# Token-to-slot matmuls and their accumulation moved one turn later in the projection pipeline, with a new order in the last turns

A Trainium2 kernel in raw Bass, reviewed for correctness before it was run.

## The reference

~~~python
import numpy as np
import jax
import jax.numpy as jnp
def _softmax(x, axis=-1):
    return jax.nn.softmax(x, axis=axis)
def _gelu(x):
    return jax.nn.gelu(x, approximate=True)
def _silu(x):
    return jax.nn.silu(x)
def _sigmoid(x):
    return jax.nn.sigmoid(x)
def _layernorm(x, axis=-1, eps=1e-05):
    m = jnp.mean(x, axis=axis, keepdims=True)
    v = jnp.var(x, axis=axis, keepdims=True)
    return (x - m) / jnp.sqrt(v + eps)
def _scatter_add(tgt, idx, src, axis=0):
    return tgt.at[idx].add(src)
def _segment_sum(src, seg, n):
    return jax.ops.segment_sum(src, seg, n)
kernel_name = 'mk_prb_d1_jaxref_r4_87b623'
def setup_inputs(seed: int=0):
    np.random.seed(seed)
    _w = jnp.asarray
    def _L0_attn_setup():
        import jax, jax.numpy as jnp
        import numpy as np
        D_MODEL = 256
        N_HEADS = 16
        D_K = D_MODEL // N_HEADS
        SEQ = 1024
        BATCH = 2
        LOCAL_WINDOW = 128
        SCALE = 1.0 / float(np.sqrt(D_K))
        INIT = 1.0 / float(np.sqrt(D_MODEL))
        def _local_mask(seq_len: int) -> jnp.ndarray:
            i = jnp.arange(seq_len)[:, None]
            j = jnp.arange(seq_len)[None, :]
            return (j <= i) & (j >= i - LOCAL_WINDOW)
        key = jax.random.key(seed)
        ks = jax.random.split(key, 9)
        mk = lambda k: jax.random.normal(k, (D_MODEL, D_MODEL), dtype=jnp.float32) * INIT
        return {'x': jax.random.normal(ks[0], (BATCH, SEQ, D_MODEL), dtype=jnp.float32), 'Wq': mk(ks[1]), 'bq': jnp.zeros((D_MODEL,), jnp.float32), 'Wk': mk(ks[2]), 'bk': jnp.zeros((D_MODEL,), jnp.float32), 'Wv': mk(ks[3]), 'bv': jnp.zeros((D_MODEL,), jnp.float32), 'Wo': mk(ks[4]), 'bo': jnp.zeros((D_MODEL,), jnp.float32)}
    _L0_attn_in = _L0_attn_setup()
    def _L0_ffn_setup():
        import jax, jax.numpy as jnp
        import numpy as np
        E = 8
        H = 256
        M = 512
        K = 2
        SE = 1
        BSZ, SEQ = (2, 256)
        W_SCALE = 0.02
        key = jax.random.key(seed)
        ks = jax.random.split(key, 9)
        return {'x': jax.random.normal(ks[0], (BSZ, SEQ, H), jnp.float32), 'gate_w': jax.random.normal(ks[1], (E, H), jnp.float32) * W_SCALE, 'beta': jnp.zeros((E,), jnp.float32), 'gate_proj_w': jax.random.normal(ks[2], (E, H, M), jnp.float32) * W_SCALE, 'up_proj_w': jax.random.normal(ks[3], (E, H, M), jnp.float32) * W_SCALE, 'down_proj_w': jax.random.normal(ks[4], (E, M, H), jnp.float32) * W_SCALE, 'shared_gate_w': jax.random.normal(ks[5], (SE, H, M), jnp.float32) * W_SCALE, 'shared_up_w': jax.random.normal(ks[6], (SE, H, M), jnp.float32) * W_SCALE, 'shared_down_w': jax.random.normal(ks[7], (SE, M, H), jnp.float32) * W_SCALE}
    _L0_ffn_in = _L0_ffn_setup()
    _d = {'L0_attn_x': _L0_attn_in['x'], 'L0_attn_Wq': _L0_attn_in['Wq'], 'L0_attn_bq': _L0_attn_in['bq'], 'L0_attn_Wk': _L0_attn_in['Wk'], 'L0_attn_bk': _L0_attn_in['bk'], 'L0_attn_Wv': _L0_attn_in['Wv'], 'L0_attn_bv': _L0_attn_in['bv'], 'L0_attn_Wo': _L0_attn_in['Wo'], 'L0_attn_bo': _L0_attn_in['bo'], 'L0_ffn_gate_w': _L0_ffn_in['gate_w'], 'L0_ffn_beta': _L0_ffn_in['beta'], 'L0_ffn_gate_proj_w': _L0_ffn_in['gate_proj_w'], 'L0_ffn_up_proj_w': _L0_ffn_in['up_proj_w'], 'L0_ffn_down_proj_w': _L0_ffn_in['down_proj_w'], 'L0_ffn_shared_gate_w': _L0_ffn_in['shared_gate_w'], 'L0_ffn_shared_up_w': _L0_ffn_in['shared_up_w'], 'L0_ffn_shared_down_w': _L0_ffn_in['shared_down_w']}
    _x0 = _d['L0_attn_x']
    _d['L0_attn_x'] = jax.random.normal(jax.random.fold_in(jax.random.key(seed), 1), (16, 512, 256), dtype=_x0.dtype)
    del _x0
    return _d
def reference(L0_attn_x, L0_attn_Wq, L0_attn_bq, L0_attn_Wk, L0_attn_bk, L0_attn_Wv, L0_attn_bv, L0_attn_Wo, L0_attn_bo, L0_ffn_gate_w, L0_ffn_beta, L0_ffn_gate_proj_w, L0_ffn_up_proj_w, L0_ffn_down_proj_w, L0_ffn_shared_gate_w, L0_ffn_shared_up_w, L0_ffn_shared_down_w):
    def _L0_attn_ref(x, Wq, bq, Wk, bk, Wv, bv, Wo, bo):
        import jax, jax.numpy as jnp
        import numpy as np
        D_MODEL = 256
        N_HEADS = 16
        D_K = D_MODEL // N_HEADS
        SEQ = 1024
        BATCH = 2
        LOCAL_WINDOW = 128
        SCALE = 1.0 / float(np.sqrt(D_K))
        INIT = 1.0 / float(np.sqrt(D_MODEL))
        def _local_mask(seq_len: int) -> jnp.ndarray:
            i = jnp.arange(seq_len)[:, None]
            j = jnp.arange(seq_len)[None, :]
            return (j <= i) & (j >= i - LOCAL_WINDOW)
        B, S, _ = x.shape
        q = (x @ Wq.T + bq).reshape(B, S, N_HEADS, D_K)
        k = (x @ Wk.T + bk).reshape(B, S, N_HEADS, D_K)
        v = (x @ Wv.T + bv).reshape(B, S, N_HEADS, D_K)
        scores = jnp.einsum('bqhd,bkhd->bhqk', q, k) * SCALE
        mask = _local_mask(S)[None, None]
        scores = jnp.where(mask, scores, jnp.float32(-10000.0))
        attn = jax.nn.softmax(scores, axis=-1) + jnp.float32(1e-09)
        ctx = jnp.einsum('bhqk,bkhd->bqhd', attn, v).reshape(B, S, D_MODEL)
        return ctx @ Wo.T + bo
    def _L0_ffn_ref(x, gate_w, beta, gate_proj_w, up_proj_w, down_proj_w, shared_gate_w, shared_up_w, shared_down_w):
        import jax, jax.numpy as jnp
        import numpy as np
        E = 8
        H = 256
        M = 512
        K = 2
        SE = 1
        BSZ, SEQ = (2, 256)
        W_SCALE = 0.02
        B0, S0, H0 = x.shape
        xt = x.reshape(-1, H0)
        B = xt.shape[0]
        logits = xt @ gate_w.T
        _, idx = jax.lax.top_k(logits + beta, K)
        probs = jax.nn.sigmoid(jnp.take_along_axis(logits, idx, axis=-1))
        c = jnp.zeros((B, E), xt.dtype).at[jnp.arange(B)[:, None], idx].add(probs)
        g = jnp.einsum('bh,ehm->bem', xt, gate_proj_w)
        u = jnp.einsum('bh,ehm->bem', xt, up_proj_w)
        h = jax.nn.silu(g) * u
        eo = jnp.einsum('bem,emh->beh', h, down_proj_w)
        combined = jnp.einsum('beh,be->bh', eo, c)
        sg = jnp.einsum('bh,ehm->bem', xt, shared_gate_w)
        su = jnp.einsum('bh,ehm->bem', xt, shared_up_w)
        sh = jax.nn.silu(sg) * su
        shared_out = jnp.einsum('bem,emh->beh', sh, shared_down_w).sum(axis=1)
        return (combined + shared_out).reshape(B0, S0, H0)
    x = L0_attn_x
    xn = _layernorm(x, axis=-1)
    x = x + _L0_attn_ref(xn, L0_attn_Wq, L0_attn_bq, L0_attn_Wk, L0_attn_bk, L0_attn_Wv, L0_attn_bv, L0_attn_Wo, L0_attn_bo) + _L0_ffn_ref(xn, L0_ffn_gate_w, L0_ffn_beta, L0_ffn_gate_proj_w, L0_ffn_up_proj_w, L0_ffn_down_proj_w, L0_ffn_shared_gate_w, L0_ffn_shared_up_w, L0_ffn_shared_down_w)
    return x
_drawn_inputs = setup_inputs
def setup_inputs(seed=0):
    import zlib
    import numpy as np
    out = dict(_drawn_inputs(seed))
    spreads = {'L0_attn_bq': (0.0, 0.507),
     'L0_attn_bk': (0.0, 2.0),
     'L0_attn_bv': (0.0, 0.1),
     'L0_attn_bo': (0.0, 0.1),
     'L0_ffn_beta': (0.0, 0.654)}
    factors = {'L0_ffn_gate_w': 3.443,
     'L0_ffn_gate_proj_w': 2.948,
     'L0_ffn_up_proj_w': 2.922,
     'L0_ffn_down_proj_w': 2.916,
     'L0_ffn_shared_gate_w': 2.991,
     'L0_ffn_shared_up_w': 2.944,
     'L0_ffn_shared_down_w': 2.956}
    for name, (base, spread) in spreads.items():
        noise = np.random.default_rng([zlib.crc32(name.encode()), seed]).standard_normal(out[name].shape)
        drawn = base * np.exp(spread * noise) if base else spread * noise
        out[name] = jnp.asarray(drawn.astype(out[name].dtype))
    for name, factor in factors.items():
        out[name] = (out[name] * factor).astype(out[name].dtype)
    return out
~~~

## The kernel before

This version passed the check below.

Parts that the change does not touch are left out, as marked.

~~~python
from contextlib import ExitStack
import concourse.bass as bass
from concourse import mybir
F32 = mybir.dt.float32
F32R = mybir.dt.float32r
BF16 = mybir.dt.bfloat16
F16 = mybir.dt.float16
U32 = mybir.dt.uint32
I32 = mybir.dt.int32
ALU = mybir.AluOpType
ACT = mybir.ActivationFunctionType
AX = mybir.AxisListType
ds = bass.ds
P = 128
PLAIN_WORDS = 20480
SPLIT_WORDS = 29696
EPS = 1e-5
ATTN_EPS = 1e-9
MASKED = -10000.0
def moe_attention_layer(nc, x, wq_t, wk_t, wv_t, wo_t, bq, bk, bv, bo, gate_t, beta,
                        gate_w, up_w, down_w, sh_gate, sh_up, sh_down, out):
    B, S, D = x.shape
    E = gate_w.shape[0]
    M = gate_w.shape[2]
    KD = D // P
    MC = M // P
    T = S // P
    NT = B * T
    H = 16
    DH = D // H
    SCALE = 1.0 / float(DH) ** 0.5
    HG = 4
    G = H // HG
    BLK = S
    NBLK = (2 * B * S + E * (BLK - 1)) // BLK
    ROWS = NBLK * BLK
    HALF = BLK // 2
    NPAIR = (2 * B * S // HALF - E) // 2
    NSOLO = (2 * B * S + E * (HALF - 1)) // HALF - 2 * NPAIR
    NRUN = NPAIR + NSOLO
    NBARE = 2 * NBLK - 2 * NPAIR - NSOLO
    NLIST = NRUN + NBARE
    xf = x.rearrange("b s d -> (b s) d")
    of = out.rearrange("b s d -> (b s) d")
    xn_d = nc.dram_tensor("xn_d", (B * S, D), F32).ap()
    y_d = nc.dram_tensor("y_d", (ROWS, D), F32).ap()
    q_d = nc.dram_tensor("q_d", (B, D, 2, S), F32).ap()
    k_d = nc.dram_tensor("k_d", (B, D, 2, S), F32).ap()
    v_d = nc.dram_tensor("v_d", (B, P, T, D + E), F32).ap()
    ctx = ExitStack()
    with ctx:
        def sb(name, shape, dt):
            return ctx.enter_context(nc.sbuf_tensor(name, shape, dt))
        def sem(name):
            return ctx.enter_context(nc.semaphore(name))
        psum = ctx.enter_context(nc.psum_tensor("psum", [P, 8, 512], F32))
        plain_arena = sb("plain_arena", [P, PLAIN_WORDS], F32)
        split_arena = sb("split_arena", [P, SPLIT_WORDS], F32R)
        def layout(arena, words):
            at = [0]
            def take(*shape):
                n = 1
                for m in shape:
                    n *= m
                assert at[0] + n <= words, (at[0] + n, words)
                view = arena[:, at[0]:at[0] + n]
                at[0] += n
                names = "abcde"[:len(shape)]
                sizes = {c: m for c, m in zip(names, shape)}
# ... lines 70 to 84 left out
        NC = NBLK * BLK // P
        order = sb("order", [P, NC], U32)
        vtot = sb("vtot", [P, B, KD], F32)
        rz_d = nc.dram_tensor("rz_d", (2, 2 * HG, S), F32).ap()
# ... lines 89 to 108 left out
        PASSES = ((0, 0), (0, 1), (1, 0))
# ... lines 110 to 116 left out
        ROW_SLOTS = 4
        FOUR = 4
        L = D + E
# ... lines 120 to 210 left out
        p_xhi = sem("p_xt_hi")
        p_xlo = sem("p_xt_lo")
        p_mm = sem("p_projected")
        p_hi = sem("p_proj_hi")
# ... lines 215 to 228 left out
        MARKED = 5
        p_om = sem("p_order_summed")
        p_or = sem("p_order_read")
        p_os = sem("p_order_steps")
        p_ord = sem("p_order_known")
# ... lines 234 to 243 left out
        LN, RT, RUN_STEPS = 9, 24, 8
        GROUPS = [(0,), (1,), (2,)] + [(b, b + 1) for b in range(3, B - 1, 2)] + [(B - 1,)]
        GROUP_OF = {b: (g, k) for g, group in enumerate(GROUPS) for k, b in enumerate(group)}
# ... lines 247 to 249 left out
        def over_turns(turn):
            for t in range(-2, B + 2):
                turn(t, t % ROW_SLOTS, t // ROW_SLOTS)
        def at(t, r, q, k):
            b = t + k
            if isinstance(b, int) and not 0 <= b < B:
# ... lines 256 to 267 left out
        def p_sync(sp):
# ... lines 269 to 286 left out
            def turn(t, r, q):
                b, u, n = at(t, r, q, 4)
                if b is not None and t >= 0:
                    sp.wait_ge(p_xnr, t + 1)
                    load(b, u)
                b, u, n = at(t, r, q, -2)
                if b is not None and b < B - 1:
                    store_qk(sp, b, u % 2)
                b, u, n = at(t, r, q, 0)
                if b is not None:
                    v = u % 2
                    sp.wait_ge(p_vb, T * b + T)
                    sp.dma_start(v_d[ds(b, 1), :, :, :].rearrange("o p a c -> p (o a c)"),
                                 p_v[:, v, :, :].rearrange("p a c -> p (a c)")).then_inc(p_vst[v], 16)
            over_turns(turn)
        def p_gpsimd(pool):
            pool.memset(eps[:, :], EPS).then_inc(s_const, 1)
            pool.memset(ident[:, :], 0.0).then_inc(s_pz, 1)
            pool.wait_ge(s_pz, 1)
            pool.affine_select(out=ident[:, :], in_=ident[:, :], compare_op=ALU.not_equal, fill=1.0,
                               base=0, pattern=[[-1, P]], channel_multiplier=1).then_inc(s_const, 1)
            pool.memset(order_f[:, :], 0.0).then_inc(s_oz, 1)
            pool.iota(steps_i[:, 0:E], [[1, E]], base=0, channel_multiplier=0).then_inc(s_iota, 1)
            pool.iota(steps_i[:, E:2 * E], [[0, E]], base=0, channel_multiplier=1).then_inc(s_iota, 1)
            pool.iota(steps_i[:, 2 * E:2 * E + NC], [[1, NC]], base=0, channel_multiplier=0).then_inc(s_iota, 1)
            pool.memset(before[:, :], 1.0).then_inc(s_pz, 1)
            pool.memset(mask[:, :], 0.0).then_inc(s_pz, 1)
            pool.memset(ones[:, :], 1.0).then_inc(s_const, 1)
            pool.wait_ge(s_pz, 3)
            pool.affine_select(out=before[:, :], in_=before[:, :], compare_op=ALU.is_gt, fill=0.0,
                               base=0, pattern=[[1, P]], channel_multiplier=-1).then_inc(s_const, 1)
            pool.affine_select(out=mask[:, 0:P], in_=mask[:, 0:P], compare_op=ALU.is_ge,
                               fill=MASKED / SCALE, base=0, pattern=[[1, P]],
                               channel_multiplier=-1).then_inc(s_const, 1)
            pool.affine_select(out=mask[:, P:2 * P], in_=mask[:, P:2 * P], compare_op=ALU.is_ge,
                               fill=MASKED / SCALE, base=0, pattern=[[-1, P]],
                               channel_multiplier=1).then_inc(s_const, 1)
            pool.wait_ge(s_steps, 1)
            ROUND = 12582912.0
            def chain(b):
                k = [0]
                def then(ins):
                    k[0] += 1
                    ins.then_inc(p_ps, 1)
                    pool.wait_ge(p_ps, 6 * b + k[0])
                return then
            for b in range(B):
                v = b % 2
                flat = slot[:, b * T:(b + 1) * T, :].rearrange("p t k -> p (t k)")
                pool.wait_ge(p_at, b + 1)
                if b >= 2:
                    pool.wait_ge(p_om, b + 1)
                    pool.wait_ge(p_ch, (2 * T - MARKED) * (b - 1))
                then = chain(b)
                then(pool.tensor_copy(slot_at[:, :], flat))
                then(pool.tensor_scalar(slot_pc[:, 1, :], slot_at[:, :], 1.0 / P, 0.5 * (1 - P) / P, ALU.mult, ALU.add))
                then(pool.tensor_scalar(slot_pc[:, 1, :], slot_pc[:, 1, :], ROUND, None, ALU.add))
                then(pool.tensor_scalar(col_at[:, v, :], slot_pc[:, 1, :], -ROUND, None, ALU.add))
                then(pool.tensor_scalar(slot_pc[:, 0, :], col_at[:, v, :], -float(P), None, ALU.mult))
                then(pool.tensor_tensor(slot_pc[:, 0, :], slot_pc[:, 0, :], slot_at[:, :], ALU.add))
                for n in range(2 * T):
                    last = pool.tensor_scalar(in_row[:, v, n, :], steps_f[:, 0:P], slot_pc[:, 0, n:n + 1], None, ALU.is_equal)
                    if n < MARKED and b < B - 1:
                        a = b % FOUR * T + n // 2
                        pool.tensor_scalar(in_col[:, v, n, :], steps_f[:, :], col_at[:, v, n:n + 1],
                                           within[:, a:a + 1], ALU.is_equal, ALU.mult)
                last.then_inc(p_oh, 1)
        def p_tensor(pe):
            def turn_rows(b, v):
                pe.wait_ge(p_xnr, b + 1)
                after(pe, p_xlo, b)
                after(pe, p_rd, b - 2)
                after(pe, p_or, b - 2)
                for c in range(KD):
                    for a in range(T):
                        last = pe.transpose(psum[:, c, a * P:(a + 1) * P],
                                            p_xn[:, v, a, c * P:(c + 1) * P], ident[:, :])
                last.then_inc(p_tr, 1)
            def queries_or_keys(b, v, k, chunks=range(KD)):
                for m in chunks:
                    pe.wait_ge(p_lo, 4 * b + 2 * k + m + 1)
                    split_products(pe, psum[:, 2 + 2 * k + m, :], [
                        (lambda part, c=c: wqk[:, part, k, c, m * P:(m + 1) * P],
                         lambda part, c=c: p_xt[:, v, part, c, :]) for c in range(KD)]).then_inc(p_mm, 1)
            def values_and_logits(b, v):
                pe.wait_ge(p_xlo, b + 1)
                for a in range(T):
                    after(pe, p_vb, T * b + a - 1)
                    out = psum[:, 6 + a % 2, 0:L]
                    split_products(pe, out, [
                        (lambda part, c=c: p_xt[:, v, part, c, a * P:(a + 1) * P],
                         lambda part, c=c: wvg[:, part, c, :]) for c in range(KD)]).then_inc(p_vm, 1)
            def prefix(b):
                pe.wait_ge(p_mb, b + 1)
                pe.wait_ge(p_xlo, min(b + 3, B) if isinstance(b, int) else b + 3)
                pe.matmul(psum[:, 0, 0:T * E], before[:, :], member[:, :, :].rearrange("p a e -> p (a e)"),
                          start=True, stop=False, skip_group_check=True)
                for a in range(T):
                    last = pe.matmul(
                        psum[:, 0, (a + 1) * E:(T + 1) * E].rearrange("p (n e) -> p n e", e=E), ones[:, :],
                        member[:, a:a + 1, :].to_broadcast([P, T - a, E]), start=False, stop=(a == T - 1),
                        skip_group_check=True)
                last.then_inc(p_pre, 1)
            def tokens_to_slots(b, v):
                pe.wait_ge(p_oh, b + 1)
                pe.wait_ge(p_ch, (2 * T - MARKED) * (b + 1))
                if b == B - 1:
                    pe.wait_ge(p_lastc, 1)
                pe.wait_ge(p_or, b + 1)
                for n in range(2 * T):
                    last = pe.matmul(psum[:, 1, 0:NC], in_row[:, v, n, :], in_col[:, v, n, :],
                                     start=(n == 0), stop=(n == 2 * T - 1))
                last.then_inc(p_om, 1)
            def rank_blocks():
                pe.wait_ge(p_hu, 1)
                pe.matmul(psum[:, 0, 64:66], before[:, :], halves_used[:, :], start=True, stop=True)
                pe.matmul(psum[:, 0, 66:68], ones[:, :], halves_used[:, :], start=True, stop=True).then_inc(p_rk, 1)
            def list_runs():
                pe.wait_ge(p_rs, RUN_STEPS)
                for n, (first, second) in enumerate(((own_f, own_f), (unit_id[:, 0:1], unit_id[:, 1:2]))):
                    at = 128 + 64 * n
                    pe.matmul(psum[0:1, 0, at:at + NLIST], first[0:NBLK, :], in_list[0:NBLK, 0:NLIST],
                              start=True, stop=False, skip_group_check=True)
                    last = pe.matmul(psum[0:1, 0, at + NPAIR:at + NLIST], second[0:NBLK, :], in_list[0:NBLK, NLIST:],
                                     start=False, stop=True, skip_group_check=True)
                last.then_inc(p_rl, 1)
            def turn(t, r, q):
                old_b, old_u, _ = at(t, r, q, -2)
                done_b, _, _ = at(t, r, q, -1)
                b, u, _ = at(t, r, q, 0)
                next_b, next_u, _ = at(t, r, q, 1)
                if t == B + 1:
                    rank_blocks()
                if old_b is not None:
                    queries_or_keys(old_b, old_u, 0)
                if next_b is not None:
                    turn_rows(next_b, next_u % 2)
                elif done_b is not None and b is None:
                    prefix(done_b)
                if t == B + 1:
                    list_runs()
                    queries_or_keys(old_b, old_u, 1, (0,))
                    tokens_to_slots(old_b, old_u % 2)
                    queries_or_keys(old_b, old_u, 1, (1,))
                    return
                if old_b is not None:
                    queries_or_keys(old_b, old_u, 1)
                if b is not None:
                    if isinstance(b, int) and b == 0:
                        pe.wait_ge(s_wlo, 3)
                    values_and_logits(b, u)
                    if done_b is not None:
                        prefix(done_b)
                if old_b is not None:
                    tokens_to_slots(old_b, old_u % 2)
            pe.sem_inc(p_om, 2)
            pe.wait_ge(s_const, 6)
            over_turns(turn)
            pe.wait_ge(p_vb, T * B)
            for m in range(KD):
                for c in range(KD):
                    last = pe.matmul(psum[:, 6, m * B:(m + 1) * B], wvg_raw[:, c, m * P:(m + 1) * P], xsum[:, c, :],
                                     start=(c == 0), stop=(c == KD - 1))
            last.then_inc(p_vs, 1)
        def p_scalar(act):
            def root(g):
                w = len(GROUPS[g]) * T
                act.wait_ge(p_ln, LN * g + 3)
                act.activation(part[:, 9, 0:w], part[:, 4, 0:w], ACT.Sqrt, bias=eps[:, 0:1]).then_inc(p_root, 1)
            def normalise(b, u, n):
                v = u % 2
                g, k = GROUP_OF[b]
                act.wait_ge(p_ln, LN * g + LN)
                after(act, p_xst[v], 16 * pairs(u, n))
                after(act, p_tr, b - 1)
                for a in range(T):
                    last = act.activation(p_xn[:, v, a, :], p_x[:, u, a, :], ACT.Identity,
                                          bias=shifted[:, g % 2, k * T + a:k * T + a + 1],
                                          scale=rstd[:, g % 2, k * T + a:k * T + a + 1])
                last.then_inc(p_xnr, 1)
                act.wait_ge(p_xnr, b + 1)
                act.dma_start(xn_d[ds(b * S, S), :].rearrange("(a p) d -> p a d", p=P),
                              p_xn[:, v, :, :]).then_inc(p_xst[v], 16)
            def rows_hi(b, u):
                act.wait_ge(p_tr, b + 1)
                for c in range(KD):
                    act.activation(p_xt[:, u, 0, c, :], psum[:, c, :], ACT.Identity,
                                   accum_out=xsum[:, c, ds(b, 1)]).then_inc(p_xhi, 1)
            def proj_hi(b, u, n, k):
                v = u % 2
                if k == 0:
                    after(act, p_qst[v], 64 * pairs(u, n))
                for m in range(KD):
                    act.wait_ge(p_mm, 4 * b + 2 * k + m + 1)
                    act.activation(p_qk[:, v, k, 0, m, :], psum[:, 2 + 2 * k + m, :], ACT.Identity,
                                   bias=bqk[:, k, m:m + 1]).then_inc(p_hi, 1)
            def mark_column(b, u, n):
                done, a = (2 * T - MARKED) * b + n - MARKED, b % FOUR * T + n // 2
                act.wait_ge(p_ps, 6 * b + 4)
                after(act, p_ch, done if b == B - 1 and n == MARKED else done - 1)
                act.activation(apart[:, n % 2, :], steps_f[:, :], ACT.Abs, bias=col_at[:, u % 2, n:n + 1], scale=-1.0
                               ).then_inc(p_ca, 1)
                act.wait_ge(p_ca, done + 1)
                after(act, p_om, b + 1)
                act.activation(in_col[:, u % 2, n, :], apart[:, n % 2, :], ACT.Relu, bias=within[:, a:a + 1],
                               scale=within_neg[:, a:a + 1]).then_inc(p_ch, 1)
            def values_out(b, u, n, tiles):
                v = u % 2
                if tiles[0] == 0:
                    after(act, p_vst[v], 16 * pairs(u, n))
                    after(act, p_at, b - 1)
                for a in tiles:
                    act.wait_ge(p_vm, T * b + a + 1)
                    act.copy(p_v[:, v, a, :], psum[:, 6 + a % 2, 0:L]).then_inc(p_vb, 1)
            def turn(t, r, q):
                now, later, next_, old = (at(t, r, q, k) for k in (0, 2, 1, -2))
                if t == B + 1:
                    for n in range(MARKED, 2 * T):
                        mark_column(old[0], old[1], n)
                if old[0] is not None:
                    if isinstance(t, int) and t == 2:
                        act.wait_ge(s_small, 64)
                    proj_hi(*old, 0)
                if begins_group(t) is not None:
                    root(begins_group(t))
                if next_[0] is not None:
                    rows_hi(next_[0], next_[1])
                if old[0] is not None:
                    proj_hi(*old, 1)
                for a in range(T):
                    if now[0] is not None:
                        values_out(*now, (a,))
                    if old[0] is not None and t < B + 1 and a > 0 and MARKED + a - 1 < 2 * T:
                        mark_column(old[0], old[1], MARKED + a - 1)
                if later[0] is not None:
                    normalise(*later)
# ... lines 523 to 530 left out
        def p_vector(dve):
# ... lines 532 to 628 left out
            def rows_lo(b, u):
                for c in range(KD):
                    dve.wait_ge(p_xhi, 2 * b + c + 1)
                    last = dve.tensor_tensor(p_xt[:, u, 1, c, :], psum[:, c, :],
                                             p_xt[:, u, 0, c, :].bitcast(F32), ALU.subtract)
                last.then_inc(p_xlo, 1)
            def proj_lo(b, u, k):
                for m in range(KD):
                    dve.wait_ge(p_hi, 4 * b + 2 * k + m + 1)
                    dve.scalar_tensor_tensor(out=p_qk[:, u % 2, k, 1, m, :], in0=psum[:, 2 + 2 * k + m, :],
                                             scalar=bqk[:, k, m:m + 1],
                                             in1=p_qk[:, u % 2, k, 0, m, :].bitcast(F32),
                                             op0=ALU.add, op1=ALU.subtract).then_inc(p_lo, 1)
            def token_places(b):
                g = b // FOUR
                here = order_f[:, :] if g == 0 else order_g[:, g - 1, :]
                dve.wait_ge(p_om, b + 3)
                dve.wait_ge(p_or, b + 1)
                if g > 0 and b % FOUR == 0:
                    dve.tensor_copy(here, psum[:, 1, 0:NC]).then_inc(p_or, 1)
                else:
                    dve.tensor_tensor(here, psum[:, 1, 0:NC], here, ALU.add).then_inc(p_or, 1)
                if g > 0 and b % FOUR == FOUR - 1:
                    dve.wait_ge(p_or, b + 2)
                    dve.tensor_scalar(order_t[:, :], here, 1.0, float(FOUR * S * g), ALU.min, ALU.mult)
                    dve.tensor_tensor(order_f[:, :], order_f[:, :], here, ALU.add).then_inc(p_os, 1)
                    dve.wait_ge(p_os, 2 * g - 1)
# ... lines 656 to 697 left out
                dve.tensor_scalar(halves_used[:, 0:1], rows_used[:, 2:3], float(HALF), None, ALU.is_gt)
                dve.tensor_scalar(halves_used[:, 1:2], rows_used[:, 2:3], 0.0, None, ALU.is_gt).then_inc(p_hu, 1)
                then(dve.tensor_tensor(own_cmp[:, :, :], own_cmp[:, :, :],
                                       turn_of[:, :].unsqueeze(1).to_broadcast([P, B + 1, E]), ALU.mult))
                then(dve.tensor_reduce(own_f[:, :], flat, AX.X, ALU.add))
                assert k[0] == 6
            def run_places():
                then, k = chain(p_rs, RUN_STEPS, 0)
                pairs_before, used_before = ranks[:, 0:1], ranks[:, 1:2]
                paired = pair_at[:, 0:1]
                dve.wait_ge(p_hu, 1)
                dve.wait_ge(p_rk, 1)
                dve.tensor_scalar(unused[:, :], halves_used[:, :], 0.0, None, ALU.is_equal)
                then(dve.tensor_copy(ranks[:, :], psum[:, 0, 64:68]))
                dve.tensor_scalar(solo_at[:, 0:1], pairs_before, float(NPAIR), -2.0, ALU.min, ALU.mult)
                dve.tensor_tensor(solo_at[:, 1:2], pairs_before, used_before, ALU.add)
                dve.scalar_tensor_tensor(out=bare_at[:, 0:1], in0=ranks[:, 2:3], scalar=-2.0 * NPAIR,
                                         in1=ranks[:, 3:4], op0=ALU.add, op1=ALU.add)
                then(dve.scalar_tensor_tensor(out=paired, in0=pairs_before, scalar=float(NPAIR),
                                              in1=halves_used[:, 0:1], op0=ALU.is_lt, op1=ALU.mult))
                dve.tensor_tensor(solo_at[:, 2:3], solo_at[:, 0:1], solo_at[:, 1:2], ALU.add)
                dve.tensor_tensor(bare_at[:, 1:2], unit_id[:, 1:2], solo_at[:, 1:2], ALU.subtract)
                for h in range(2):
                    dve.scalar_tensor_tensor(out=picked[:, h:h + 1], in0=paired, scalar=0.0,
                                             in1=halves_used[:, 1 - h:2 - h], op0=ALU.is_equal, op1=ALU.mult)
                then(dve.scalar_tensor_tensor(out=pair_at[:, 1:2], in0=pairs_before, scalar=1.0, in1=paired,
                                              op0=ALU.add, op1=ALU.mult))
                then(dve.tensor_tensor(bare_at[:, 2:3], bare_at[:, 1:2], bare_at[:, 0:1], ALU.add))
                for h in range(2):
                    dve.scalar_tensor_tensor(out=place_of[:, 0, h:h + 1], in0=solo_at[:, 2:3], scalar=float(h + 1),
                                             in1=picked[:, h:h + 1], op0=ALU.add, op1=ALU.mult)
                then(dve.tensor_tensor(bare_at[:, 3:4], bare_at[:, 2:3], unused[:, 1:2], ALU.add))
                for h in range(2):
                    last = dve.tensor_tensor(place_of[:, 1, h:h + 1], bare_at[:, 2 + h:3 + h], unused[:, 1 - h:2 - h],
                                             ALU.mult)
                then(last)
                then(dve.tensor_tensor(listed_at[:, :], place_of[:, 0, :], place_of[:, 1, :], ALU.add))
                dve.tensor_scalar(in_list[:, 0:NPAIR], steps_one[:, :], pair_at[:, 1:2], None, ALU.is_equal)
                for h in range(2):
                    at = NPAIR + h * (NSOLO + NBARE)
                    last = dve.tensor_scalar(in_list[:, at:at + NSOLO + NBARE], steps_one[:, 0:NSOLO + NBARE],
                                             listed_at[:, h:h + 1], None, ALU.is_equal)
                then(last)
                assert k[0] == RUN_STEPS
            def last_columns():
                v = (B - 1) % 2
                dve.wait_ge(p_ps, 6 * (B - 1) + 4)
                for n in range(MARKED):
                    a = (B - 1) % FOUR * T + n // 2
                    last = dve.tensor_scalar(in_col[:, v, n, :], steps_f[:, :], col_at[:, v, n:n + 1],
                                             within[:, a:a + 1], ALU.is_equal, ALU.mult)
                last.then_inc(p_lastc, 1)
            def order_known():
                dve.wait_ge(p_os, 2 * (B // FOUR - 1))
                dve.tensor_scalar(order[:, :], order_f[:, :], -1.0, 0.0, ALU.add, ALU.max).then_inc(p_ord, 1)
            def run_list():
                dve.wait_ge(p_rl, 1)
                dve.tensor_copy(sched[0:1, :, :], psum[0:1, 0, 128:256].rearrange("p (n w) -> p n w", n=2)[:, :, 0:NLIST]
                                ).then_inc(p_own, 1)
            def turn(t, r, q):
                ahead, later, next_, done, old = (at(t, r, q, k) for k in (3, 2, 1, -1, -2))
                if t <= 0:
                    statistics(*later)
                if t >= 0 and ahead[0] is not None:
                    statistics(*ahead)
                if begins_group(t) is not None:
                    variance(begins_group(t))
                if done[0] is not None:
                    choose(done[0], done[1])
                if begins_group(t) is not None:
                    inverse_root(begins_group(t))
                if isinstance(t, int) and t == -2:
                    first_state()
                    split_weights()
                if next_[0] is not None:
                    rows_lo(next_[0], next_[1])
                if isinstance(t, int) and t == B:
                    allot(done[0])
                if t == B + 1:
                    run_places()
                    last_columns()
                    run_list()
                    proj_lo(old[0], old[1], 0)
                    token_places(old[0])
                    order_known()
                    proj_lo(old[0], old[1], 1)
                    return
                if old[0] is not None:
                    proj_lo(old[0], old[1], 0)
                    proj_lo(old[0], old[1], 1)
                if done[0] is not None and not (isinstance(t, int) and t == B):
                    allot(done[0])
                if t == B:
                    block_use()
                if old[0] is not None:
                    token_places(old[0])
            dve.sem_inc(p_lo, 2 * KD)
            dve.sem_inc(p_or, 1)
            over_turns(turn)
        split_take = layout(split_arena, SPLIT_WORDS)
        split_take(2, KD, D)
        c_w = split_take(2, 2, 3, 1024)
        c_xt = split_take(2, 2, KD, S)
        c_h = split_take(2, 2, MC, S)
        b_k = split_take(G, 2, S)
        plain_take = layout(plain_arena, PLAIN_WORDS)
        c_x = plain_take(T, D)
        c_sg = plain_take(2, S)
        c_y = plain_take(2, T, D)
        c_hf = plain_take(2, S)
        c_zeros = plain_take(D)
        plain_take(3840 - D)
        c_raw = plain_take(3, 1024)
        RUNS = ((True, 0), (False, 0), (True, 1), (True, 2), (False, 1), (True, 3))
        ROUNDS = NPAIR // 4
        assert NPAIR % 4 == 0 and NSOLO == 2 * ROUNDS + 1
        b_raw = plain_take(3, 1024)
        b_w = c_w[:, 1, :, :, :]
        b_q = c_h[:, 1, :, :, :].rearrange("p a m s -> p (a m s)").rearrange("p (g c s) -> p g c s", g=G, c=2)
        b_ldw = sem("b_shared_loaded")
        b_whi = sem("b_shared_hi")
        b_wlo = sem("b_shared_lo")
        b_kz = sem("b_k_zeroed")
        b_nz = sem("b_maxima_zeroed")
        c_ldw = [sem(f"c_raw_loaded{n}") for n in range(3)]
        c_ldx = sem("c_rows_gathered")
        c_tr = sem("c_transposed")
        c_xhi = sem("c_xt_hi")
        c_xlo = sem("c_xt_lo")
        c_whi = sem("c_w_hi")
        c_wlo = sem("c_gate_up_w_lo")
        c_dlo = sem("c_down_w_lo")
        c_ix = sem("c_run_rows_staged")
        c_zero = sem("c_zero_rows_ready")
        c_bare = sem("c_unused_rows_zeroed")
        c_gu = sem("c_gate_up")
        c_silu = sem("c_silu")
        c_mul = sem("c_hidden")
        c_hhi = sem("c_hidden_hi")
        c_hlo = sem("c_hidden_lo")
        c_dn = sem("c_down")
        c_yc = sem("c_y_copied")
        c_st = [sem(f"c_y_stored{u}") for u in range(2)]
        def gate_up(pe, m, out, w, xt):
            for n in range(2):
                last = split_products(pe, out(m, n), [
                    (lambda part, c=c: w(part, n, c * M + m * P, P), lambda part, c=c: xt(part, c))
                    for c in range(KD)])
            return last
        def down(pe, m, tiles, h, w):
            for a in range(tiles):
                for k, (p, q) in enumerate(PASSES):
                    last = pe.matmul(psum[:, 6 + a // 2, (a % 2) * D:(a % 2 + 1) * D],
                                     h(p, m, a), w(q, 2, m * D, D),
                                     start=(m == 0 and k == 0 and a % 2 == 0), stop=(m == MC - 1 and k == 2),
                                     skip_group_check=True)
            return last
        def is_last(i):
# ... lines 856 to 860 left out
        def run(i, k):
            if k == len(RUNS):
                i, k = i + 1, 0
            if is_last(i):
                return len(RUNS) * ROUNDS, False, NPAIR, TILES[-1] * ROUNDS
            wide, at = RUNS[k]
            place = 4 * i + at if wide else NPAIR + 1 + 2 * i + at
            return len(RUNS) * i + k, wide, place, TILES[-1] * i + TILES[k]
        TILES = [0]
# ... lines 870 to 907 left out
        def load_qk(sp, b, g):
            hold_after(sp, b_t, 32 * b + 8 * g + 8 - 32)
            for par in range(2):
                at = 64 * par
                for k, (dram, tile) in enumerate(((q_d, b_q), (k_d, b_k))):
                    rows = dram[ds(b, 1), g * 64:(g + 1) * 64, :, :].rearrange(
                        "o (p q d) w s -> q (o d) w p s", q=2, d=DH)[par]
                    sp.dma_start(tile[at:at + 16, g, :, :].bitcast(F32), rows[:, k, :, :]).then_inc(b_ldqk[g], 16)
                    sp.dma_start(tile[at + 16:at + 48, g, :, :].bitcast(F32), rows.rearrange("d w p s -> (d w) p s")
                                 ).then_inc(b_ldqk[g], 16)
        def c_sync(sp):
# ... lines 919 to 1009 left out
        def c_tensor(pe):
# ... lines 1011 to 1019 left out
            def body(i, k):
                n, wide, _, _ = run(i, k)
                u, tiles = k % 2, (T if wide else T // 2)
                cols = tiles * P
                w = lambda part, n, at, cols: c_w[:, u, part, n, at:at + cols]
                pe.wait_ge(c_xlo, n + 1)
                pe.wait_ge(c_wlo, 2 * n + 2)
                for m in range(MC):
                    if wide:
                        pe.wait_ge(c_mul, 4 * n + m + 1)
                    elif m % 2 == 0:
                        pe.wait_ge(c_mul, 4 * n + m // 2 + 1)
                    gate_up(pe, m, lambda m, n: product(m, n, wide), w,
# ... lines 1033 to 1203 left out
        LAG_TM, LAG_M, LAG_T, LAG_SEL, LAG_V, LAG_U = 5, 6, 8, 10, 14, 15
        LAG_RC, LAG_RS, LAG_SP, LAG_N, LAG_CH, LAG_CL = 17, 18, 19, 21, 22, 23
# ... lines 1206 to 1338 left out
        def b_tensor(pe):
# ... lines 1340 to 1402 left out
            def gate_or_up(b, m, n):
                if n == 0:
# ... lines 1405 to 1407 left out
                    else:
                        pe.wait_ge(b_gt, 4 * b + m)
                elif m == 0:
                    after(pe, b_fin, 2 * (b - 1) + 2)
                else:
# ... lines 1413 to 1416 left out
            HIDDEN = [(0, 0), (0, 1), (1, 0), (1, 1), (0, 2), (0, 3), (1, 2), (1, 3)] + [
                (m, a) for m in range(2, MC) for a in range(T)]
            CONTEXT = [(c, a) for half in range(2) for c in range(KD) for a in (2 * half, 2 * half + 1)]
# ... lines 1420 to 1466 left out
        def b_scalar(act):
# ... lines 1468 to 1496 left out
            def copy_sums(b, g):
# ... lines 1498 to 1500 left out
                act.copy(b_u[:, g % 2, :], psum[:, 4, :]).then_inc(b_ue, 1)
                c, at = g // 2, 32 * (g % 2)
                act.wait_ge(b_ue, 4 * b + g + 1)
                if g % 2 == 0:
                    after(act, b_clo, 2 * b + c - 1)
                act.dma_start(b_zc[at:at + 32, c, :], b_u[1:P:32, g % 2, :]).then_inc(b_zl[g % 2], 16)
                act.dma_start(b_uc[2 * at:2 * at + 64, c, :], b_u[0:P:2, g % 2, :]).then_inc(b_ul[g % 2], 16)
            def context_hi(b, c):
                act.wait_ge(b_uz, 2 * b + c + 1)
# ... lines 1510 to 1585 left out
        def b_vector(dve):
            def masked_max(b, r):
                g, p, half = r // 4, r % 4 // 2, r % 2
                for par in range(2):
                    hold(dve, b_s, 32 * b + 2 * r + par + 1)
                    for i in (2 * half, 2 * half + 1):
                        cols, at = (P if i == 0 else 2 * P), (i % 2) * 2 * P
                        col = p * 4 + i
                        last = dve.tensor_tensor_reduce(
                            b_junk[:, 2 * par + i % 2, 0:cols], psum[:, par, at:at + cols],
                            mask[:, 2 * P - cols:2 * P], -1.0, 3e38, ALU.add, ALU.min,
                            b_nm[:, g % 2, 8 * par + col:8 * par + col + 1])
                    last.then_inc(b_mx, 1)
# ... lines 1599 to 1678 left out
def kernel(**inputs):
# ... lines 1680 to 1696 left out
    for name, a in laid.items():
        a = _np.ascontiguousarray(a)
        arrays[f"in_{name}"] = a
        args.append(nc.dram_tensor(f"in_{name}", a.shape, mybir.dt.from_np(a.dtype), kind="ExternalInput").ap())
    args.append(nc.dram_tensor("out_0", pre["L0_attn_x"].shape, F32, kind="ExternalOutput").ap())
# ... lines 1702 to 1705 left out
~~~

## The change

The one-hot matmuls that turn token slots into the row order (`tokens_to_slots`) and the Vector engine's accumulation of them (`token_places`) now run three turns behind the current block instead of two. This gives GpSimd and ScalarE a further turn to build `in_row` and `in_col` before TensorE needs them. On TensorE the work now sits between the value projection and `prefix`, with its own `p_xlo` wait for bank 1. Turn B handles two blocks, so the tail in turn B+1 stays as it was.

~~~diff
--- before.py
+++ after.py
@@ -355,9 +355,9 @@
             def turn_rows(b, v):
                 pe.wait_ge(p_xnr, b + 1)
                 after(pe, p_xlo, b)
                 after(pe, p_rd, b - 2)
-                after(pe, p_or, b - 2)
+                after(pe, p_or, b - 3)
                 for c in range(KD):
                     for a in range(T):
                         last = pe.transpose(psum[:, c, a * P:(a + 1) * P],
                                             p_xn[:, v, a, c * P:(c + 1) * P], ident[:, :])
@@ -414,10 +414,13 @@
                 old_b, old_u, _ = at(t, r, q, -2)
                 done_b, _, _ = at(t, r, q, -1)
                 b, u, _ = at(t, r, q, 0)
                 next_b, next_u, _ = at(t, r, q, 1)
+                listed_b, listed_u, _ = at(t, r, q, -3)
                 if t == B + 1:
                     rank_blocks()
+                if t == B:
+                    tokens_to_slots(listed_b, listed_u % 2)
                 if old_b is not None:
                     queries_or_keys(old_b, old_u, 0)
                 if next_b is not None:
                     turn_rows(next_b, next_u % 2)
@@ -434,11 +437,14 @@
                 if b is not None:
                     if isinstance(b, int) and b == 0:
                         pe.wait_ge(s_wlo, 3)
                     values_and_logits(b, u)
+                    if listed_b is not None:
+                        pe.wait_ge(p_xlo, min(t + 2, B))
+                        tokens_to_slots(listed_b, listed_u % 2)
                     if done_b is not None:
                         prefix(done_b)
-                if old_b is not None:
+                if t == B:
                     tokens_to_slots(old_b, old_u % 2)
             pe.sem_inc(p_om, 2)
             pe.wait_ge(s_const, 6)
             over_turns(turn)
@@ -755,8 +761,10 @@
                 dve.tensor_copy(sched[0:1, :, :], psum[0:1, 0, 128:256].rearrange("p (n w) -> p n w", n=2)[:, :, 0:NLIST]
                                 ).then_inc(p_own, 1)
             def turn(t, r, q):
                 ahead, later, next_, done, old = (at(t, r, q, k) for k in (3, 2, 1, -1, -2))
+                if t == B:
+                    token_places(t - 3)
                 if t <= 0:
                     statistics(*later)
                 if t >= 0 and ahead[0] is not None:
                     statistics(*ahead)
@@ -788,10 +796,11 @@
                 if done[0] is not None and not (isinstance(t, int) and t == B):
                     allot(done[0])
                 if t == B:
                     block_use()
-                if old[0] is not None:
                     token_places(old[0])
+                elif t >= 3:
+                    token_places(t - 3)
             dve.sem_inc(p_lo, 2 * KD)
             dve.sem_inc(p_or, 1)
             over_turns(turn)
         split_take = layout(split_arena, SPLIT_WORDS)
~~~

## The check

The check is the build for the chip, then a run in the instruction-level simulator with its race detector on. The run must end, and the outputs must be finite and agree with the reference within bounds. The ways it can end:

A. it passes
B. a data race: two accesses to the same memory (SBUF, PSUM or DRAM) that nothing orders, a PSUM bank conflict among them
C. a semaphore race: a wait that different increments can meet, or an increment or clear that is not ordered with a wait and can change what the wait sees
D. deadlock or hang: instructions wait on each other for ever, whether the build finds the cycle, the simulator stops, or the run times out
E. NaN or inf turns up in an output or on the way
F. wrong values: finite, but they differ from the reference by more than the check allows
G. a read of memory that was never written or still holds another tile's data, or an access out of bounds
H. the build refuses the kernel: no space, an operand or instruction that the hardware rules do not allow, or a check of the builder such as low-precision accumulation
I. the chip stops the program with an error

## The review, before the run

**Coverage.** B=16 and T=4, so turns run from -2 to 17. TensorE issues `tokens_to_slots` for blocks 0..12 in turns 3..15, block 13 at the head of turn 16, 14 at its end, and 15 in turn 17. The Vector engine issues `token_places` in the same order. Each block appears once, and `listed_u % 2` equals the block's parity.

**PSUM bank 1.** The writers are `turn_rows` and `tokens_to_slots`. The readers are `rows_hi`, `rows_lo` and `token_places`.
- In turn t, `turn_rows(t+1)` waits for `p_or >= b-3 = t-2`. With the initial increment, that means `token_places(t-4)` is done, and that block was the last one written into the bank. Safe.
- `pe.wait_ge(p_xlo, min(t + 2, B))` means `rows_lo(t+1)` is done. `rows_lo` waited on `p_xhi`, so ScalarE's read is done too. Safe.
- In turn 16 no transposes remain, and `p_or >= b+1` orders the two matmul groups. Safe.

**Bank 0.** `prefix` keeps its `p_mb` and `p_xlo` waits. Safe.

**`in_row`, `in_col`, `col_at`.** GpSimd waits for `p_om >= b+1` and `p_ch >= 3(b-1)`. ScalarE's Relu waits for `p_om >= b+1`. These counts follow the block, not the turn, so they stay exact.

**Deadlock.** `tokens_to_slots(t-3)` needs GpSimd block t-3, ScalarE marks from turn t-1, and `token_places(t-4)` from turn t-1. GpSimd block t-2 needs TensorE turn t-1. Every edge points to an earlier turn or to earlier work in the same turn. Turn 16 also closes: `token_places(13)` waits only on the head of TensorE's turn.

**Numerics.** Accumulation order, `order_g` grouping and `p_os` counts are unchanged.

**Least trusted: `apart` in `mark_column`.** This two-slot ScalarE scratch is indexed `n % 2`, with n = 5, 6, 7 per block. The slots go 1, 0, 1, then 1 again, so n=5 of block b overwrites the slot that the Relu for n=7 of block b-1 reads. That Relu raises `p_ch` to 3b. The guard `after(act, p_ch, done if b == B - 1 and n == MARKED else done - 1)` asks for only 3b-1, except in the last block. All other blocks rely on indirect ordering.

Previously TensorE's turn t-1 ended with `tokens_to_slots(t-3)`, which waits for `p_ch >= 3(t-2) = 3b`. ScalarE's `p_mm` wait in turn t then inherited that. Now this matmul comes after `values_and_logits(t)`, too late for the Abs that follows `values_out(t, (1,))`. What remains:
- Turns up to 14: `normalise(t+1)` at the end of ScalarE's turn t-1 waits on its own `p_xnr`, which covers the Relu.
- Turn 16: `tokens_to_slots(13)` now leads TensorE's turn and waits for `p_ch >= 42`, ahead of the `p_mm` that ScalarE awaits. Covered.
- Turn 17: the explicit `done`. Covered.
- Turn 15, block 13: `later` is None in turn 14, so there is no `normalise`. TensorE's turn 14 waited only for `p_ch >= 36`. `values_and_logits(15)` for a=1 waits for `p_vb >= 60`, the copy just before the n=7 mark of block 12. GpSimd waited for `p_ch >= 36`. The Abs itself waits for 38, and the Relu of block 12, n=7 is increment 39. No visible wait covers it.

So a ScalarE write of `apart[:, 1, :]` and an earlier ScalarE read of it have no semaphore between them. Execution in queue order would still give right values. However, the existing `p_ch` guard serves only this same-engine reuse, and its special case for block B-1 sits where indirect cover was missing. That suggests the detector wants such pairs ordered. The doubts left are whether it does, and what the omitted ScalarE lines contain.

Chances: A 31%, B 58%, C 3%, D 4%, E 0.5%, F 2%, G 1%, H 0.4%, I 0.1%.
Forecast: B.

## The result

The version failed with a data race.

~~~text
RaceCondition: Single-core race (core 0)
WRITE(plain_arena) without proper synchronization with prior op READ(plain_arena) which is Activation instruction #315, but this WRITE is only synchronized with Activation instructions through #314.
Prior Instruction I-3266 : ACT Activation wait:S[p_order_summed]>=13 out=[dt.float16@plain_arena_set+25156:[[40960, 128], [1, 156]]] in=[dt.float32@plain_arena_set+13436:[[20480, 128], [1, 156]], dt.float32@plain_arena_set+17523:[[20480, 128], [1, 1]], dt.float32@plain_arena_set+17539:[[20480, 128], [1, 1]], 0] func=ActivationFunctionType.Relu  update:S[p_columns_marked]++1
Current Instruction I-3284 : ACT Activation wait:S[p_columns_marked]>=38 out=[dt.float32@plain_arena_set+13436:[[20480, 128], [1, 156]]] in=[dt.float32@plain_arena_set+17168:[[20480, 128], [1, 156]], dt.float32@plain_arena_set+17517:[[20480, 128], [1, 1]], -1, 0] func=ActivationFunctionType.Abs  update:S[p_columns_apart]++1
~~~

## The repair

A later version passed the same check. Against the failing version:

~~~diff
--- before.py
+++ after.py
@@ -483,19 +483,19 @@
                 if k == 0:
                     after(act, p_qst[v], 64 * pairs(u, n))
                 for m in range(KD):
                     act.wait_ge(p_mm, 4 * b + 2 * k + m + 1)
                     act.activation(p_qk[:, v, k, 0, m, :], psum[:, 2 + 2 * k + m, :], ACT.Identity,
                                    bias=bqk[:, k, m:m + 1]).then_inc(p_hi, 1)
             def mark_column(b, u, n):
                 done, a = (2 * T - MARKED) * b + n - MARKED, b % FOUR * T + n // 2
                 act.wait_ge(p_ps, 6 * b + 4)
-                after(act, p_ch, done if b == B - 1 and n == MARKED else done - 1)
+                after(act, p_ch, done if n == MARKED else done - 1)
                 act.activation(apart[:, n % 2, :], steps_f[:, :], ACT.Abs, bias=col_at[:, u % 2, n:n + 1], scale=-1.0
                                ).then_inc(p_ca, 1)
                 act.wait_ge(p_ca, done + 1)
                 after(act, p_om, b + 1)
                 act.activation(in_col[:, u % 2, n, :], apart[:, n % 2, :], ACT.Relu, bias=within[:, a:a + 1],
                                scale=within_neg[:, a:a + 1]).then_inc(p_ch, 1)
             def values_out(b, u, n, tiles):
                 v = u % 2
                 if tiles[0] == 0:
~~~

## Why

**The fault.** `apart` is a two-slot ScalarE scratch, written by Abs and read by Relu in `mark_column`, and indexed `apart[:, n % 2, :]`. ScalarE marks n = 5, 6, 7 of each ordinary block. The slots therefore run 1, 0, 1, and the next block starts at slot 1 again. The Abs for n=5 of block b overwrites what the Relu for n=7 of block b-1 reads.

That Relu is increment 3b of `p_ch`. For n=5, `done` is `(2 * T - MARKED) * b + n - MARKED` = 3b. The guard `after(act, p_ch, done if b == B - 1 and n == MARKED else done - 1)` therefore asks only for 3b-1, except in the last block. The guard is one short at every block boundary but the last, so safety there depended on other waits.

**The message.** The earlier Relu waits for `p_order_summed >= 13`, which is `after(act, p_om, b + 1)` with b=12. The later Abs waits for `p_columns_marked >= 38`. Since done-1 = 38, done = 39, which is b=13, n=5. Both touch word 13436, which is slot 1. Of block 12's two slot-1 Relus, n=5 is increment 37 and the wait for 38 covers it. The unordered one is n=7, increment 39. It is Activation #315, and the write is ordered only through #314.

**Why the change exposed it.** Block b is marked in turn b+2, so block 13 is marked in turn 15.
- Before the change, TensorE's turn 14 ended with `tokens_to_slots(12)`, which waits for `p_ch >= 39`. ScalarE's turn 15 begins with `proj_hi`, whose `p_mm` wait follows that matmul, so the order was inherited.
- After the change, turn 14 issues `tokens_to_slots(11)`, which waits only for 36. Block 12's turn comes in turn 15, behind `values_and_logits(15)`.
- ScalarE's Abs comes after `values_out(15, (1,))`. The matmul behind that copy waits for `p_vb >= 60`. Increment 60 is the copy issued just before the n=7 mark of block 12.

In earlier turns, `normalise` at the end of ScalarE's turn waits on its own later `p_xnr` increment, which lies behind the Relu. Turn 14 has no `later` block, because 14 + 2 = B, so this cover ends there. Block 13 is the first boundary with no cover, which agrees with the report. Turn 16 would have been covered by `tokens_to_slots(13)` at its head, waiting for 42, and block 15 by the old special case.

**The repair.** The only changed line is `after(act, p_ch, done if n == MARKED else done - 1)`. The first mark of every block now waits for 3b, which includes the Relu for n=7 of the block before. The other two marks were already right:
- n=6 waits for 3b, and slot 0's last reader was 3(b-1)+2.
- n=7 waits for 3b+1, which is the Relu for n=5.

It is a real ordering edge stated at the buffer itself, and no longer depends on TensorE's schedule. It cannot deadlock, since ScalarE waits only for its own earlier instruction. The rest of the change stands untouched in the diff shown: the moved matmuls, the `p_or` and `p_xlo` waits and the `token_places` order. The later version passed.

**Not settled.** Which edges the detector actually credited in the passing version is read from the code. Some ScalarE lines are left out.

## On a chip

Harm on a chip looks unlikely: both instructions are on ScalarE, the read comes first, and the code puts four `proj_hi` activations and two `values_out` copies between them. The Trainium skill's page "TensorE: Matmul & The Clock Gate" calls the ScalarE queue strict FIFO. No run on a chip is shown, and the pages measure no write-after-read on this engine.

## The review in hindsight

The review named the fault and the letter. The deciding step was to ask what each boundary between blocks of `apart` inherited once `tokens_to_slots` moved: "TensorE's turn 14 waited only for `p_ch >= 36`", against "The Abs itself waits for 38, and the Relu of block 12, n=7 is increment 39."

It closed the other turns one by one, with `normalise`, the head of turn 16 and the special case. That left block 13 in turn 15, exactly the pair in the tool's message. It also read the existing exception for `B - 1` as evidence that the detector wants same-engine reuse ordered, which the run bears out. The recounts of banks 0 and 1 were right and showed no fault.

## What to carry to other kernels

When a consumer is moved later in a pipeline, list every wait that other engines inherited from its old place, including waits that protect buffers the moved work never touches. For a rotating scratch, check the slot sequence across the boundary between blocks: an odd count on two slots repeats a slot when the slot index starts again with each block, and a "one behind" guard is then one short. Check the last turns separately, because stages that have run out of blocks take their waits with them. The race detector used here also demands such an order between two activations of the same engine, ScalarE.
